# DLRM tower: row transposes interleaved with the one-hot lookups, setup moved to other buffers and engines, and top layers 2 and 3 delayed into the next tile

A Trainium2 kernel in raw Bass, reviewed for correctness before it was run.

## The reference

~~~python
import numpy as np
import jax
import jax.numpy as jnp
def _softmax(x, axis=-1):
    return jax.nn.softmax(x, axis=axis)
def _gelu(x):
    return jax.nn.gelu(x, approximate=True)
def _silu(x):
    return jax.nn.silu(x)
def _sigmoid(x):
    return jax.nn.sigmoid(x)
def _layernorm(x, axis=-1, eps=1e-05):
    m = jnp.mean(x, axis=axis, keepdims=True)
    v = jnp.var(x, axis=axis, keepdims=True)
    return (x - m) / jnp.sqrt(v + eps)
def _scatter_add(tgt, idx, src, axis=0):
    return tgt.at[idx].add(src)
def _segment_sum(src, seg, n):
    return jax.ops.segment_sum(src, seg, n)
kernel_name = 'mk_dlrm_tower_d1_rec_r8_892607'
def setup_inputs(seed: int=0):
    np.random.seed(seed)
    _w = jnp.asarray
    def _rec_inputs():
        import jax
        import jax.numpy as jnp
        _tk = jax.random.key(seed)
        ids = jnp.stack([jax.random.randint(jax.random.fold_in(_tk, 200 + f), (512,), 0, v, jnp.int32) for f, v in enumerate([1000, 1250, 12500, 1250, 12500, 1000, 125000, 1000, 12500, 1250, 12500, 1000, 1250, 1250, 1250, 1250, 1250, 12500, 1000, 1250, 1000, 1250, 1000, 1000, 1000, 1000])], axis=1)
        tbl_0 = 0.05 * jax.random.normal(jax.random.fold_in(_tk, 500 + 0), (1000, 128), jnp.float32)
        tbl_1 = 0.05 * jax.random.normal(jax.random.fold_in(_tk, 500 + 1), (1250, 128), jnp.float32)
        tbl_2 = 0.05 * jax.random.normal(jax.random.fold_in(_tk, 500 + 2), (12500, 128), jnp.float32)
        tbl_3 = 0.05 * jax.random.normal(jax.random.fold_in(_tk, 500 + 3), (1250, 128), jnp.float32)
        tbl_4 = 0.05 * jax.random.normal(jax.random.fold_in(_tk, 500 + 4), (12500, 128), jnp.float32)
        tbl_5 = 0.05 * jax.random.normal(jax.random.fold_in(_tk, 500 + 5), (1000, 128), jnp.float32)
        tbl_6 = 0.05 * jax.random.normal(jax.random.fold_in(_tk, 500 + 6), (125000, 128), jnp.float32)
        tbl_7 = 0.05 * jax.random.normal(jax.random.fold_in(_tk, 500 + 7), (1000, 128), jnp.float32)
        tbl_8 = 0.05 * jax.random.normal(jax.random.fold_in(_tk, 500 + 8), (12500, 128), jnp.float32)
        tbl_9 = 0.05 * jax.random.normal(jax.random.fold_in(_tk, 500 + 9), (1250, 128), jnp.float32)
        tbl_10 = 0.05 * jax.random.normal(jax.random.fold_in(_tk, 500 + 10), (12500, 128), jnp.float32)
        tbl_11 = 0.05 * jax.random.normal(jax.random.fold_in(_tk, 500 + 11), (1000, 128), jnp.float32)
        tbl_12 = 0.05 * jax.random.normal(jax.random.fold_in(_tk, 500 + 12), (1250, 128), jnp.float32)
        tbl_13 = 0.05 * jax.random.normal(jax.random.fold_in(_tk, 500 + 13), (1250, 128), jnp.float32)
        tbl_14 = 0.05 * jax.random.normal(jax.random.fold_in(_tk, 500 + 14), (1250, 128), jnp.float32)
        tbl_15 = 0.05 * jax.random.normal(jax.random.fold_in(_tk, 500 + 15), (1250, 128), jnp.float32)
        tbl_16 = 0.05 * jax.random.normal(jax.random.fold_in(_tk, 500 + 16), (1250, 128), jnp.float32)
        tbl_17 = 0.05 * jax.random.normal(jax.random.fold_in(_tk, 500 + 17), (12500, 128), jnp.float32)
        tbl_18 = 0.05 * jax.random.normal(jax.random.fold_in(_tk, 500 + 18), (1000, 128), jnp.float32)
        tbl_19 = 0.05 * jax.random.normal(jax.random.fold_in(_tk, 500 + 19), (1250, 128), jnp.float32)
        tbl_20 = 0.05 * jax.random.normal(jax.random.fold_in(_tk, 500 + 20), (1000, 128), jnp.float32)
        tbl_21 = 0.05 * jax.random.normal(jax.random.fold_in(_tk, 500 + 21), (1250, 128), jnp.float32)
        tbl_22 = 0.05 * jax.random.normal(jax.random.fold_in(_tk, 500 + 22), (1000, 128), jnp.float32)
        tbl_23 = 0.05 * jax.random.normal(jax.random.fold_in(_tk, 500 + 23), (1000, 128), jnp.float32)
        tbl_24 = 0.05 * jax.random.normal(jax.random.fold_in(_tk, 500 + 24), (1000, 128), jnp.float32)
        tbl_25 = 0.05 * jax.random.normal(jax.random.fold_in(_tk, 500 + 25), (1000, 128), jnp.float32)
        _rk = jax.random.fold_in(_tk, 7)
        r_dense_features = -0.000520686 + 1.00062 * jax.random.normal(jax.random.fold_in(_rk, 101), (512, 128), jnp.float32)
        W_top1 = 0.0405887 * jax.random.normal(jax.random.fold_in(_tk, 801), (607, 512), jnp.float32)
        W_top2 = 0.0441942 * jax.random.normal(jax.random.fold_in(_tk, 802), (512, 256), jnp.float32)
        W_top3 = 0.0625 * jax.random.normal(jax.random.fold_in(_tk, 803), (256, 1), jnp.float32)
        b_top1 = jnp.zeros((512,), jnp.float32)
        b_top2 = jnp.zeros((256,), jnp.float32)
        return (r_dense_features, ids, tbl_0, tbl_1, tbl_2, tbl_3, tbl_4, tbl_5, tbl_6, tbl_7, tbl_8, tbl_9, tbl_10, tbl_11, tbl_12, tbl_13, tbl_14, tbl_15, tbl_16, tbl_17, tbl_18, tbl_19, tbl_20, tbl_21, tbl_22, tbl_23, tbl_24, tbl_25, W_top1, b_top1, W_top2, b_top2, W_top3)
    r_dense_features, ids, tbl_0, tbl_1, tbl_2, tbl_3, tbl_4, tbl_5, tbl_6, tbl_7, tbl_8, tbl_9, tbl_10, tbl_11, tbl_12, tbl_13, tbl_14, tbl_15, tbl_16, tbl_17, tbl_18, tbl_19, tbl_20, tbl_21, tbl_22, tbl_23, tbl_24, tbl_25, W_top1, b_top1, W_top2, b_top2, W_top3 = _rec_inputs()
    def _L0_rec_setup():
        import jax, jax.numpy as jnp
        import numpy as np
        NUM_SPARSE = 26
        EMBED_DIM = 128
        BATCH = 2048
        key = jax.random.key(seed)
        k1, k2 = jax.random.split(key)
        dense_features = jax.random.normal(k1, (BATCH, EMBED_DIM), dtype=jnp.float32)
        sparse_features = jax.random.normal(k2, (BATCH, NUM_SPARSE, EMBED_DIM), dtype=jnp.float32)
        return {'dense_features': dense_features, 'sparse_features': sparse_features}
    _L0_rec_all = _L0_rec_setup()
    _L0_rec_in = {k: v for k, v in _L0_rec_all.items() if k in ()}
    del _L0_rec_all
    return {'r_dense_features': r_dense_features, 'ids': ids, 'tbl_0': tbl_0, 'tbl_1': tbl_1, 'tbl_2': tbl_2, 'tbl_3': tbl_3, 'tbl_4': tbl_4, 'tbl_5': tbl_5, 'tbl_6': tbl_6, 'tbl_7': tbl_7, 'tbl_8': tbl_8, 'tbl_9': tbl_9, 'tbl_10': tbl_10, 'tbl_11': tbl_11, 'tbl_12': tbl_12, 'tbl_13': tbl_13, 'tbl_14': tbl_14, 'tbl_15': tbl_15, 'tbl_16': tbl_16, 'tbl_17': tbl_17, 'tbl_18': tbl_18, 'tbl_19': tbl_19, 'tbl_20': tbl_20, 'tbl_21': tbl_21, 'tbl_22': tbl_22, 'tbl_23': tbl_23, 'tbl_24': tbl_24, 'tbl_25': tbl_25, 'W_top1': W_top1, 'b_top1': b_top1, 'W_top2': W_top2, 'b_top2': b_top2, 'W_top3': W_top3}
def reference(r_dense_features, ids, tbl_0, tbl_1, tbl_2, tbl_3, tbl_4, tbl_5, tbl_6, tbl_7, tbl_8, tbl_9, tbl_10, tbl_11, tbl_12, tbl_13, tbl_14, tbl_15, tbl_16, tbl_17, tbl_18, tbl_19, tbl_20, tbl_21, tbl_22, tbl_23, tbl_24, tbl_25, W_top1, b_top1, W_top2, b_top2, W_top3):
    import jax
    import jax.numpy as jnp
    def _L0_rec_ref(dense_features, sparse_features):
        import jax, jax.numpy as jnp
        import numpy as np
        NUM_SPARSE = 26
        EMBED_DIM = 128
        BATCH = 2048
        F = NUM_SPARSE + 1
        combined = jnp.concatenate([dense_features[:, None, :], sparse_features], axis=1)
        interactions = jnp.einsum('bfd,bgd->bfg', combined, combined)
        iu, ju = jnp.triu_indices(F, k=1)
        interactions_flat = interactions[:, iu, ju]
        return jnp.concatenate([dense_features, interactions_flat], axis=1)
    e = jnp.stack([tbl_0[ids[:, 0]], tbl_1[ids[:, 1]], tbl_2[ids[:, 2]], tbl_3[ids[:, 3]], tbl_4[ids[:, 4]], tbl_5[ids[:, 5]], tbl_6[ids[:, 6]], tbl_7[ids[:, 7]], tbl_8[ids[:, 8]], tbl_9[ids[:, 9]], tbl_10[ids[:, 10]], tbl_11[ids[:, 11]], tbl_12[ids[:, 12]], tbl_13[ids[:, 13]], tbl_14[ids[:, 14]], tbl_15[ids[:, 15]], tbl_16[ids[:, 16]], tbl_17[ids[:, 17]], tbl_18[ids[:, 18]], tbl_19[ids[:, 19]], tbl_20[ids[:, 20]], tbl_21[ids[:, 21]], tbl_22[ids[:, 22]], tbl_23[ids[:, 23]], tbl_24[ids[:, 24]], tbl_25[ids[:, 25]]], axis=1)
    z = _L0_rec_ref(r_dense_features, e)
    z = z.reshape(z.shape[0], -1)
    h = jnp.concatenate([z, r_dense_features], axis=1)
    h = jnp.maximum(h @ W_top1 + b_top1, 0.0)
    h = jnp.maximum(h @ W_top2 + b_top2, 0.0)
    y = h @ W_top3
    return y
_drawn_inputs = setup_inputs
def setup_inputs(seed=0):
    import zlib
    import numpy as np
    out = dict(_drawn_inputs(seed))
    spreads = {'b_top1': (0.0, 0.1), 'b_top2': (0.0, 0.1)}
    factors = {}
    for name, (base, spread) in spreads.items():
        noise = np.random.default_rng([zlib.crc32(name.encode()), seed]).standard_normal(out[name].shape)
        drawn = base * np.exp(spread * noise) if base else spread * noise
        out[name] = jnp.asarray(drawn.astype(out[name].dtype))
    for name, factor in factors.items():
        out[name] = (out[name] * factor).astype(out[name].dtype)
    return out
~~~

## The kernel before

This version passed the check below.

~~~python
import concourse.bass as bass
from concourse import mybir
from contextlib import ExitStack
fp32 = mybir.dt.float32
fp32r = mybir.dt.float32r
int32 = mybir.dt.int32
ALU = mybir.AluOpType
ACT = mybir.ActivationFunctionType
P = 128
D = 128
TABLES = 26
F = TABLES + 1
TILES = 4
BATCH = TILES * P
ONE_HOT = [18, 20, 22, 23, 24, 25, 0]
ROWS = 1000
CH = 8
RP = ROWS // CH
GATHER = [i for i in range(TABLES) if i not in ONE_HOT]
NG = len(GATHER)
GROUPS = [(2, 1, 4), (6, 1, 4), (10, 1, 4), (14, 1, 4), (18, 2, 3)]
GROUP_AT = [sum(n for _, _, n in GROUPS[:g]) for g in range(len(GROUPS))]
assert [f + s * i for f, s, n in GROUPS for i in range(n)] == [i + 1 for i in GATHER]
Q = 32
SPG = 4
GB = 7
GROUPS_PER_ROUND = 16
ROUNDS = P // (SPG * GROUPS_PER_ROUND)
ROW_BUFS = 3
N1, N2 = 512, 256
C1, C2 = N1 // P, N2 // P
PAIRS = F * (F - 1) // 2
PAIR_LOADS = sum(((f + 1) % GB > 0) + (-(-(f + 1) // GB) < SPG) for f in range(F - 1))
def pair_row(f, g):
    return D + f * F - f * (f + 1) // 2 + g - f - 1
def load_pairs(sp, f, w_pairs, w_top1, loaded):
    k, g0 = divmod(f + 1, GB)
    loads = 0
    if g0:
        n = min(GB, F - GB * k) - g0
        r = pair_row(f, f + 1)
        sp.dma_start(w_pairs[Q * k + f:Q * k + f + 1, g0:g0 + n, :],
                     w_top1[r:r + n, :].rearrange("(o g) n -> o g n", o=1)).then_inc(loaded, 16)
        k += 1
        loads += 1
    if k < SPG:
        r = pair_row(f, GB * k)
        sp.dma_start(w_pairs[Q * k + f:P:Q, :, :],
                     w_top1[r:r + GB * (SPG - k), :].rearrange("(k g) n -> k g n", g=GB)).then_inc(loaded, 16)
        loads += 1
    return loads
def dlrm_tower(nc, A, out):
    ctx = ExitStack()
    with ctx:
        def sb(name, shape, dt=fp32):
            return ctx.enter_context(nc.sbuf_tensor(name, shape, dt))
        def sem(name):
            return ctx.enter_context(nc.semaphore(name))
        ids = sb("ids_i", [P, TILES * TABLES], int32)
        ids_f = sb("ids_f", [P, TILES * TABLES])
        ids_T = sb("ids_T", [TABLES, BATCH], fp32r)
        ident = sb("ident", [P, P])
        ident_r = sb("ident_r", [TABLES, TABLES], fp32r)
        row_of = sb("row_of", [P, CH])
        dense = sb("dense", [P, TILES, D])
        dense_T = sb("dense_T", [D, TILES, P])
        rows = sb("rows", [P, NG, ROW_BUFS, D])
        feat = sb("feat", [D, TILES, P, Q])
        RAWS, SPLITS = 3, 2
        table = sb("table", [RP, RAWS, CH * D])
        table_hi = sb("table_hi", [RP, SPLITS, CH * D], fp32r)
        table_lo = sb("table_lo", [RP, SPLITS, CH * D], fp32r)
        ids_all = sb("ids_all", [P, SPLITS, BATCH])
        one_hot = sb("one_hot", [RP, SPLITS, CH, BATCH], fp32r)
        pairs = sb("pairs", [P, GB, TILES, SPG, P // SPG])
        w_pairs = sb("w_pairs", [P, GB, N1])
        w_dense = sb("w_dense", [P, 2, N1])
        w2 = sb("w2", [P, C1, N2])
        rows8 = sb("rows8", [C1 + 2 * C2, P])
        cols8 = sb("cols8", [P, C1 + 2 * C2])
        h1 = sb("h1", [P, C1, P])
        h2 = sb("h2", [P, C2, P])
        y = sb("y", [1, BATCH])
        ps_gram = ctx.enter_context(nc.psum_tensor("ps_gram", [P, GROUPS_PER_ROUND, P], fp32))
        ps_x = [ctx.enter_context(nc.psum_tensor(f"ps_x{b}", [P, 512], fp32)) for b in range(2)]
        ps_l = [ctx.enter_context(nc.psum_tensor(f"ps_l{b}", [P, 512], fp32)) for b in range(2)]
        s_ids = sem("s_ids")
        s_small = sem("s_small")
        s_dense = sem("s_dense")
        s_w1 = sem("s_w1")
        s_wd = sem("s_wd")
        s_w2 = sem("s_w2")
        s_raw = [sem(f"s_raw{b}") for b in range(RAWS)]
        s_rows = [[sem(f"s_rows{t}_{g}") for g in range(len(GROUPS))] for t in range(TILES)]
        s_out = sem("s_out")
        s_memz = sem("s_memz")
        s_ident = sem("s_ident")
        s_zero = sem("s_zero")
        s_idsf = sem("s_idsf")
        s_idsT = sem("s_idsT")
        s_bc = sem("s_bc")
        s_hi = sem("s_hi")
        s_lo = sem("s_lo")
        s_oh = sem("s_oh")
        s_x = sem("s_x")
        s_xfree = [sem(f"s_xfree{b}") for b in range(2)]
        s_wds = sem("s_wds")
        s_gram = sem("s_gram")
        s_pk_act = sem("s_pk_act")
        s_pk_dve = sem("s_pk_dve")
        s_l = [sem(f"s_l{b}") for b in range(2)]
        s_lfree = [sem(f"s_lfree{b}") for b in range(2)]
        uses = [("dense",)] + [("look", i) for i in range(len(ONE_HOT))]
        uses += [("rows", t, g) for t in range(TILES) for g in range(len(GROUPS))]
        use_of = {u: n for n, u in enumerate(uses)}
        def bank_of(use):
            return use_of[use] % 2
        def wait_bank(eng, use):
            n = use_of[use]
            if n >= 2:
                eng.wait_ge(s_xfree[n % 2], n // 2)
        def wait_feat(eng, t):
            n = use_of[("rows", t, len(GROUPS) - 1)]
            eng.wait_ge(s_xfree[n % 2], n // 2 + 1)
            eng.wait_ge(s_xfree[1 - n % 2], (n + 1) // 2)
        BC = [len(range(b, len(ONE_HOT), 2)) for b in range(2)]
        def l_done(b, t, layer):
            return 1 + t * (3 - b) + layer
        def l_before(b, t, layer):
            return BC[b] + l_done(b, t, layer) - 1
        def feat_fields(t, f, step, n):
            return feat[:, t, :, f:f + step * (n - 1) + 1:step].rearrange("d p f -> d f p")
        block = ctx.enter_context(nc.Block())
        @block.sync
        def _(sp):
            sp.dma_start(ids[:, :], A["ids"].rearrange("(p t) f -> p (t f)", t=TILES)).then_inc(s_ids, 16)
            sp.dma_start(dense[:, :, :], A["r_dense_features"].rearrange("(p t) d -> p t d", t=TILES))\
              .then_inc(s_dense, 16)
            sp.dma_start(rows8[0:C1, :], A["b_top1"].rearrange("(c p) -> c p", p=P)).then_inc(s_small, 16)
            sp.dma_start(rows8[C1:C1 + C2, :], A["b_top2"].rearrange("(c p) -> c p", p=P)).then_inc(s_small, 16)
            sp.dma_start(rows8[C1 + C2:C1 + 2 * C2, :], A["W_top3"].rearrange("(c p) o -> c (p o)", p=P))\
              .then_inc(s_small, 16)
            for i, tb in enumerate(ONE_HOT):
                if i >= RAWS:
                    sp.wait_ge(s_lo, i - RAWS + 1)
                sp.dma_start(table[:, i % RAWS, :], A[f"tbl_{tb}"].rearrange("(p c) d -> p (c d)", c=CH))\
                  .then_inc(s_raw[i % RAWS], 16)
                if i == RAWS - 1:
                    for half, r0 in enumerate((0, D + PAIRS)):
                        sp.dma_start(w_dense[:, half, :], A["W_top1"][r0:r0 + D, :]).then_inc(s_wd, 16)
                    sp.wait_ge(s_zero, 1)
                if i >= RAWS - 1:
                    n = len(ONE_HOT) - RAWS + 1
                    for f in range(i - RAWS + 1, F - 1, n):
                        load_pairs(sp, f, w_pairs, A["W_top1"], s_w1)
            sp.dma_start(w2[:, :, :], A["W_top2"].rearrange("(c p) n -> p c n", p=P)).then_inc(s_w2, 16)
            sp.wait_ge(s_lfree[0], l_before(0, TILES - 1, 3) + 1)
            sp.dma_start(out.rearrange("(a b) c -> a (b c)", a=1), y[:, :]).then_inc(s_out, 16)
            sp.wait_ge(s_out, 16)
        @block.gpsimd
        def _(pool):
            pool.memset(ident[:, :], 0.0).then_inc(s_memz, 1)
            pool.wait_ge(s_memz, 1)
            pool.affine_select(out=ident[:, :], in_=ident[:, :], compare_op=ALU.not_equal, fill=1.0,
                               base=0, pattern=[[-1, P]], channel_multiplier=1).then_inc(s_ident, 1)
            pool.iota(row_of[:, :], pattern=[[1, CH]], base=0, channel_multiplier=CH,
                      allow_small_or_imprecise_dtypes=True).then_inc(s_ident, 1)
            pool.wait_ge(s_ids, 16)
            for t in range(TILES):
                if t >= ROW_BUFS:
                    pool.wait_ge(s_x, use_of[("rows", t - ROW_BUFS, len(GROUPS) - 1)] + 1)
                for g, (_, _, n) in enumerate(GROUPS):
                    for at in range(GROUP_AT[g], GROUP_AT[g] + n):
                        col = t * TABLES + GATHER[at]
                        pool.indirect_dma_start(
                            rows[:, at, t % ROW_BUFS, :], None, A[f"tbl_{GATHER[at]}"],
                            bass.IndirectOffsetOnAxis(ap=ids[:, col:col + 1], axis=0),
                        ).then_inc(s_rows[t][g], 16)
        def evac_rows(eng, copy, t, g):
            f, step, n = GROUPS[g]
            use = ("rows", t, g)
            eng.wait_ge(s_x, use_of[use] + 1)
            src = ps_x[bank_of(use)][:, 0:n * P].rearrange("d (f p) -> d f p", p=P)
            copy(feat_fields(t, f, step, n), src).then_inc(s_xfree[bank_of(use)], 1)
        def pack(eng, copy, t, h, quadrants, done):
            eng.wait_ge(s_gram, ROUNDS * t + h + 1)
            for j in quadrants:
                for k in range(SPG):
                    n = min(GB, F - GB * k)
                    m = GROUPS_PER_ROUND
                    src = ps_gram[Q * j:Q * j + Q, :, F * j + GB * k:F * j + GB * k + n]
                    last = copy(pairs[Q * k:Q * k + Q, 0:n, t, j, m * h:m * h + m],
                                src.rearrange("f m g -> f g m"))
            last.then_inc(done, 1)
        @block.scalar
        def _(act):
            def copy(dst, src):
                return act.activation(dst, src, ACT.Copy)
            act.wait_ge(s_ident, 1)
            copy(ident_r[:, :], ident[0:TABLES, 0:TABLES]).then_inc(s_idsT, 1)
            act.wait_ge(s_l[0], 1)
            copy(cols8[:, :], ps_l[0][:, 0:C1 + 2 * C2]).then_inc(s_lfree[0], 1)
            act.wait_ge(s_l[1], 1)
            copy(ids_T[:, :], ps_l[1][0:TABLES, :]).then_inc(s_lfree[1], 1)
            def ids_out(i):
                act.wait_ge(s_bc, i + 1)
                if i >= SPLITS:
                    act.wait_ge(s_oh, CH * (i - SPLITS + 1))
                copy(ids_all[:, i % SPLITS, :], ps_l[i % 2][:, :]).then_inc(s_lfree[i % 2], 1)
            def split_hi(i):
                act.wait_ge(s_raw[i % RAWS], 16 * (i // RAWS + 1))
                if i >= SPLITS:
                    act.wait_ge(s_x, use_of[("look", i - SPLITS)] + 1)
                copy(table_hi[:, i % SPLITS, :], table[:, i % RAWS, :]).then_inc(s_hi, 1)
            def looked_out(i):
                use = ("look", i)
                act.wait_ge(s_x, use_of[use] + 1)
                dst = feat[:, :, :, ONE_HOT[i] + 1]
                copy(dst, ps_x[bank_of(use)][:, :].rearrange("d (t p) -> d t p", t=TILES))\
                    .then_inc(s_xfree[bank_of(use)], 1)
            ids_out(0)
            split_hi(0)
            ids_out(1)
            split_hi(1)
            for i in range(len(ONE_HOT)):
                if i + 2 < len(ONE_HOT):
                    ids_out(i + 2)
                looked_out(i)
                if i + 2 < len(ONE_HOT):
                    split_hi(i + 2)
            for g in range(1, len(GROUPS), 2):
                evac_rows(act, copy, 0, g)
            act.wait_ge(s_lfree[0], 1)
            for t in range(TILES):
                nxt = t + 1 < TILES
                pack(act, copy, t, 0, (2, 3), s_pk_act)
                if nxt:
                    evac_rows(act, copy, t + 1, 1)
                pack(act, copy, t, 1, (2, 3), s_pk_act)
                act.wait_ge(s_l[1], l_done(1, t, 1))
                for c in range(2):
                    last = act.activation(h1[:, 2 + c, :], ps_l[1][:, c * P:c * P + P], ACT.Relu,
                                          bias=cols8[:, 2 + c:3 + c])
                last.then_inc(s_lfree[1], 1)
                act.wait_ge(s_l[1], l_done(1, t, 2))
                act.activation(h2[:, 1, :], ps_l[1][:, 0:P], ACT.Relu,
                               bias=cols8[:, C1 + 1:C1 + 2]).then_inc(s_lfree[1], 1)
                if nxt:
                    evac_rows(act, copy, t + 1, 3)
        @block.vector
        def _(dve):
            def copy(dst, src):
                return dve.tensor_copy(dst, src)
            dve.memset(w_pairs[:, :, :], 0.0).then_inc(s_zero, 1)
            dve.wait_ge(s_ids, 16)
            copy(ids_f[:, :], ids[:, :]).then_inc(s_idsf, 1)
            dve.wait_ge(s_x, use_of[("dense",)] + 1)
            src = ps_x[0][:, :].rearrange("d (t p) -> d t p", t=TILES)
            for t in range(TILES):
                copy(dense_T[:, t, :].rearrange("d (j m) -> d j m", j=SPG),
                     src[:, t, :].rearrange("d (m j) -> d j m", j=SPG))
            copy(feat[:, :, :, 0], src)\
                .then_inc(s_xfree[0], 1)
            for i in range(len(ONE_HOT)):
                b = i % SPLITS
                dve.wait_ge(s_hi, i + 1)
                if i >= SPLITS:
                    dve.wait_ge(s_x, use_of[("look", i - SPLITS)] + 1)
                dve.tensor_tensor(table_lo[:, b, :], table[:, i % RAWS, :], table_hi[:, b, :].bitcast(fp32),
                                  ALU.subtract).then_inc(s_lo, 1)
                if i == 0:
                    dve.wait_ge(s_ident, 2)
                dve.wait_ge(s_lfree[i % 2], i // 2 + 2)
                for c in range(CH):
                    dve.tensor_scalar(one_hot[:, b, c, :], ids_all[0:RP, b, :], row_of[0:RP, c:c + 1], None,
                                      ALU.is_equal).then_inc(s_oh, 1)
                if i == 0:
                    dve.memset(feat[:, :, :, F:Q], 0.0).then_inc(s_zero, 1)
                if i == 1:
                    dve.wait_ge(s_wd, 32)
                    dve.tensor_tensor(w_dense[:, 0, :], w_dense[:, 0, :], w_dense[:, 1, :], ALU.add)\
                       .then_inc(s_wds, 1)
            for g in range(0, len(GROUPS), 2):
                evac_rows(dve, copy, 0, g)
            dve.wait_ge(s_lfree[0], 1)
            def relu(dst, src, bias):
                return dve.tensor_scalar(dst, src, bias, 0.0, ALU.add, ALU.max)
            for t in range(TILES):
                nxt = t + 1 < TILES
                pack(dve, copy, t, 0, (0, 1), s_pk_dve)
                if nxt:
                    evac_rows(dve, copy, t + 1, 0)
                pack(dve, copy, t, 1, (0, 1), s_pk_dve)
                if nxt:
                    evac_rows(dve, copy, t + 1, 2)
                dve.wait_ge(s_l[0], l_done(0, t, 1))
                for c in range(2):
                    last = relu(h1[:, c, :], ps_l[0][:, c * P:c * P + P], cols8[:, c:c + 1])
                last.then_inc(s_lfree[0], 1)
                dve.wait_ge(s_l[0], l_done(0, t, 2))
                relu(h2[:, 0, :], ps_l[0][:, 0:P], cols8[:, C1:C1 + 1]).then_inc(s_lfree[0], 1)
                dve.wait_ge(s_l[0], l_done(0, t, 3))
                dst = y[:, :].rearrange("o (m j t) -> o t j m", j=SPG, t=TILES)[:, t, :, :]
                copy(dst, ps_l[0][0:1, 0:P].rearrange("o (j m) -> o j m", j=SPG)).then_inc(s_lfree[0], 1)
                if nxt:
                    evac_rows(dve, copy, t + 1, 4)
        @block.tensor
        def _(pe):
            pe.wait_ge(s_ident, 1)
            pe.wait_ge(s_dense, 16)
            for t in range(TILES):
                last = pe.transpose(ps_x[0][:, t * P:t * P + P], dense[:, t, :], ident[:, :])
            last.then_inc(s_x, 1)
            pe.wait_ge(s_idsf, 1)
            for t in range(TILES):
                last = pe.transpose(ps_l[1][0:TABLES, t * P:t * P + P],
                                    ids_f[:, t * TABLES:t * TABLES + TABLES], ident[:, :])
            last.then_inc(s_l[1], 1)
            pe.wait_ge(s_small, 48)
            pe.transpose(ps_l[0][:, 0:C1 + 2 * C2], rows8[:, :], ident[0:C1 + 2 * C2, 0:C1 + 2 * C2])\
              .then_inc(s_l[0], 1)
            def broadcast_ids(i):
                if i == 0:
                    pe.wait_ge(s_idsT, 1)
                    pe.wait_ge(s_lfree[1], 1)
                pe.wait_ge(s_lfree[i % 2], i // 2 + 1)
                tb = ONE_HOT[i]
                pe.matmul(ps_l[i % 2][:, :], ident_r[:, tb:tb + 1].to_broadcast([TABLES, P]), ids_T[:, :],
                          start=True, stop=True).then_inc(s_bc, 1)
            def lookup(i):
                b = i % SPLITS
                use = ("look", i)
                wait_bank(pe, use)
                pe.wait_ge(s_lo, i + 1)
                for c in range(CH):
                    pe.wait_ge(s_oh, CH * i + c + 1)
                    for part in (table_hi, table_lo):
                        last = pe.matmul(ps_x[bank_of(use)][:, :], part[:, b, c * D:c * D + D],
                                         one_hot[:, b, c, :], start=(c == 0 and part is table_hi),
                                         stop=(c == CH - 1 and part is table_lo))
                last.then_inc(s_x, 1)
            def transpose_rows(t, g):
                use = ("rows", t, g)
                wait_bank(pe, use)
                pe.wait_ge(s_rows[t][g], 16 * GROUPS[g][2])
                for n in range(GROUPS[g][2]):
                    last = pe.transpose(ps_x[bank_of(use)][:, n * P:n * P + P],
                                        rows[:, GROUP_AT[g] + n, t % ROW_BUFS, :], ident[:, :])
                last.then_inc(s_x, 1)
            def grams(t, h):
                r = ROUNDS * t + h
                if h == 0:
                    wait_feat(pe, t)
                if r >= 1:
                    pe.wait_ge(s_pk_act, r)
                    pe.wait_ge(s_pk_dve, r)
                for m in range(GROUPS_PER_ROUND):
                    at = (h * GROUPS_PER_ROUND + m) * SPG
                    samples = feat[:, t, at:at + SPG, :]
                    last = pe.matmul(ps_gram[:, m, 0:SPG * F], samples.rearrange("d s f -> d (s f)"),
                                     samples[:, :, 0:F], start=True, stop=True)
                last.then_inc(s_gram, 1)
            def layer1(t):
                if t == 0:
                    pe.wait_ge(s_wds, 1)
                    pe.wait_ge(s_w1, 16 * PAIR_LOADS)
                pe.wait_ge(s_pk_act, ROUNDS * (t + 1))
                pe.wait_ge(s_pk_dve, ROUNDS * (t + 1))
                for c in range(C1):
                    b = c // 2
                    if c % 2 == 0:
                        pe.wait_ge(s_lfree[b], l_before(b, t, 1))
                    o = ps_l[b][:, (c % 2) * P:(c % 2) * P + P]
                    pe.matmul(o, w_dense[:, 0, c * P:c * P + P], dense_T[:, t, :], start=True, stop=False)
                    for g in range(GB):
                        kp = P if GB * (SPG - 1) + g < F else P - Q
                        last = pe.matmul(o, w_pairs[0:kp, g, c * P:c * P + P],
                                         pairs[0:kp, g, t, :, :].rearrange("p j m -> p (j m)"),
                                         start=False, stop=(g == GB - 1))
                    if c % 2:
                        last.then_inc(s_l[b], 1)
            def layer2(t):
                if t == 0:
                    pe.wait_ge(s_w2, 16)
                pe.wait_ge(s_lfree[0], l_before(0, t, 2))
                pe.wait_ge(s_lfree[1], l_before(1, t, 2))
                for m in range(C2):
                    for c in range(C1):
                        last = pe.matmul(ps_l[m][:, 0:P], w2[:, c, m * P:m * P + P], h1[:, c, :],
                                         start=(c == 0), stop=(c == C1 - 1))
                    last.then_inc(s_l[m], 1)
            def layer3(t):
                pe.wait_ge(s_lfree[0], l_before(0, t, 3))
                pe.wait_ge(s_lfree[1], l_before(1, t, 3))
                for m in range(C2):
                    last = pe.matmul(ps_l[0][0:1, 0:P], cols8[:, C1 + C2 + m:C1 + C2 + m + 1],
                                     h2[:, m, :], start=(m == 0), stop=(m == C2 - 1))
                last.then_inc(s_l[0], 1)
            broadcast_ids(0)
            broadcast_ids(1)
            for i in range(len(ONE_HOT)):
                if i + 2 < len(ONE_HOT):
                    broadcast_ids(i + 2)
                lookup(i)
            for g in range(len(GROUPS)):
                transpose_rows(0, g)
            pe.wait_ge(s_zero, 2)
            for t in range(TILES):
                nxt = t + 1 < TILES
                grams(t, 0)
                if nxt:
                    transpose_rows(t + 1, 0)
                    transpose_rows(t + 1, 1)
                grams(t, 1)
                if nxt:
                    transpose_rows(t + 1, 2)
                layer1(t)
                layer2(t)
                layer3(t)
                if nxt:
                    transpose_rows(t + 1, 3)
                    transpose_rows(t + 1, 4)
_IN = (["r_dense_features", "ids"] + [f"tbl_{i}" for i in range(TABLES)]
       + ["W_top1", "b_top1", "W_top2", "b_top2", "W_top3"])
def kernel(**inputs):
    import numpy as _np
    import concourse.bacc as _bacc
    from concourse import mybir as _mybir
    from concourse.bass_utils import run_bass_kernel_spmd as _run
    nc = _bacc.Bacc("TRN2", target_bir_lowering=False, num_devices=1)
    arrays, args = {}, {}
    for name in _IN:
        a = _np.ascontiguousarray(inputs[name])
        arrays[f"in_{name}_dram"] = a
        args[name] = nc.dram_tensor(f"in_{name}_dram", a.shape, _mybir.dt.from_np(a.dtype),
                                    kind="ExternalInput").ap()
    out = nc.dram_tensor("out_0_dram", (BATCH, 1), _mybir.dt.float32, kind="ExternalOutput").ap()
    dlrm_tower(nc, args, out)
    r = _run(nc, [arrays], core_ids=[0])
    return r.results[0]["out_0_dram"]
~~~

## The change

The change shortens the serial start-up and fills PE idle time. The first seven groups of gathered rows are transposed between the seven one-hot lookups, and the later groups follow an `AFTER` schedule. The id and bias transposes move to `ps_gram` so that both `ps_l` banks are free at once. Dense evacuation and zeroing of the pad fields move to ScalarE, while layers 2 and 3 of tile t run during tile t+1's gram rounds.

~~~diff
--- before.py
+++ after.py
@@ -26,8 +26,9 @@
 GB = 7
 GROUPS_PER_ROUND = 16
 ROUNDS = P // (SPG * GROUPS_PER_ROUND)
 ROW_BUFS = 3
+AFTER = [(1, 1, 1), (1, 2, 2), (1, 2, 2), (0, 0, 0)]
 N1, N2 = 512, 256
 C1, C2 = N1 // P, N2 // P
 PAIRS = F * (F - 1) // 2
 PAIR_LOADS = sum(((f + 1) % GB > 0) + (-(-(f + 1) // GB) < SPG) for f in range(F - 1))
@@ -61,8 +62,9 @@
         ids_T = sb("ids_T", [TABLES, BATCH], fp32r)
         ident = sb("ident", [P, P])
         ident_r = sb("ident_r", [TABLES, TABLES], fp32r)
         row_of = sb("row_of", [P, CH])
+        zero = sb("zero", [P, 1])
         dense = sb("dense", [P, TILES, D])
         dense_T = sb("dense_T", [D, TILES, P])
         rows = sb("rows", [P, NG, ROW_BUFS, D])
         feat = sb("feat", [D, TILES, P, Q])
@@ -95,10 +97,13 @@
         s_out = sem("s_out")
         s_memz = sem("s_memz")
         s_ident = sem("s_ident")
         s_zero = sem("s_zero")
+        s_pad = sem("s_pad")
         s_idsf = sem("s_idsf")
+        s_set = sem("s_set")
         s_idsT = sem("s_idsT")
+        s_cols = sem("s_cols")
         s_bc = sem("s_bc")
         s_hi = sem("s_hi")
         s_lo = sem("s_lo")
         s_oh = sem("s_oh")
@@ -109,10 +114,14 @@
         s_pk_act = sem("s_pk_act")
         s_pk_dve = sem("s_pk_dve")
         s_l = [sem(f"s_l{b}") for b in range(2)]
         s_lfree = [sem(f"s_lfree{b}") for b in range(2)]
-        uses = [("dense",)] + [("look", i) for i in range(len(ONE_HOT))]
-        uses += [("rows", t, g) for t in range(TILES) for g in range(len(GROUPS))]
+        order = [("rows", t, g) for t in range(TILES) for g in range(len(GROUPS))]
+        early = order[:len(ONE_HOT)]
+        uses = [("dense",)]
+        for i, u in enumerate(early):
+            uses += [("look", i), u]
+        uses += order[len(early):]
         use_of = {u: n for n, u in enumerate(uses)}
         def bank_of(use):
             return use_of[use] % 2
         def wait_bank(eng, use):
@@ -124,32 +133,35 @@
             eng.wait_ge(s_xfree[n % 2], n // 2 + 1)
             eng.wait_ge(s_xfree[1 - n % 2], (n + 1) // 2)
         BC = [len(range(b, len(ONE_HOT), 2)) for b in range(2)]
         def l_done(b, t, layer):
-            return 1 + t * (3 - b) + layer
+            return t * (3 - b) + layer
         def l_before(b, t, layer):
             return BC[b] + l_done(b, t, layer) - 1
         def feat_fields(t, f, step, n):
             return feat[:, t, :, f:f + step * (n - 1) + 1:step].rearrange("d p f -> d f p")
         block = ctx.enter_context(nc.Block())
         @block.sync
         def _(sp):
+            def load_table(i):
+                sp.dma_start(table[:, i % RAWS, :], A[f"tbl_{ONE_HOT[i]}"].rearrange("(p c) d -> p (c d)", c=CH))\
+                  .then_inc(s_raw[i % RAWS], 16)
             sp.dma_start(ids[:, :], A["ids"].rearrange("(p t) f -> p (t f)", t=TILES)).then_inc(s_ids, 16)
+            load_table(0)
             sp.dma_start(dense[:, :, :], A["r_dense_features"].rearrange("(p t) d -> p t d", t=TILES))\
               .then_inc(s_dense, 16)
             sp.dma_start(rows8[0:C1, :], A["b_top1"].rearrange("(c p) -> c p", p=P)).then_inc(s_small, 16)
             sp.dma_start(rows8[C1:C1 + C2, :], A["b_top2"].rearrange("(c p) -> c p", p=P)).then_inc(s_small, 16)
             sp.dma_start(rows8[C1 + C2:C1 + 2 * C2, :], A["W_top3"].rearrange("(c p) o -> c (p o)", p=P))\
               .then_inc(s_small, 16)
-            for i, tb in enumerate(ONE_HOT):
+            for i in range(1, len(ONE_HOT)):
                 if i >= RAWS:
                     sp.wait_ge(s_lo, i - RAWS + 1)
-                sp.dma_start(table[:, i % RAWS, :], A[f"tbl_{tb}"].rearrange("(p c) d -> p (c d)", c=CH))\
-                  .then_inc(s_raw[i % RAWS], 16)
+                load_table(i)
                 if i == RAWS - 1:
                     for half, r0 in enumerate((0, D + PAIRS)):
                         sp.dma_start(w_dense[:, half, :], A["W_top1"][r0:r0 + D, :]).then_inc(s_wd, 16)
-                    sp.wait_ge(s_zero, 1)
+                    sp.wait_ge(s_zero, 2)
                 if i >= RAWS - 1:
                     n = len(ONE_HOT) - RAWS + 1
                     for f in range(i - RAWS + 1, F - 1, n):
                         load_pairs(sp, f, w_pairs, A["W_top1"], s_w1)
@@ -175,8 +187,19 @@
                         pool.indirect_dma_start(
                             rows[:, at, t % ROW_BUFS, :], None, A[f"tbl_{GATHER[at]}"],
                             bass.IndirectOffsetOnAxis(ap=ids[:, col:col + 1], axis=0),
                         ).then_inc(s_rows[t][g], 16)
+        after, at = {}, len(early)
+        for t in range(TILES):
+            for step in range(3):
+                n = min(AFTER[t][step], len(order) - at)
+                after[t, step] = order[at:at + n]
+                at += n
+        assert at == len(order)
+        def rows_out(eng, copy, groups):
+            for u in groups:
+                if (order.index(u) % 2 == 0) == (eng is nc.vector):
+                    evac_rows(eng, copy, *u[1:])
         def evac_rows(eng, copy, t, g):
             f, step, n = GROUPS[g]
             use = ("rows", t, g)
             eng.wait_ge(s_x, use_of[use] + 1)
@@ -195,14 +218,18 @@
         @block.scalar
         def _(act):
             def copy(dst, src):
                 return act.activation(dst, src, ACT.Copy)
+            def zero_pads(t):
+                act.activation(feat[:, t:t + 2, :, F:Q].rearrange("d t p f -> d (t p) f"),
+                               zero[:, :].unsqueeze(2).to_broadcast([D, 2 * P, Q - F]), ACT.Copy)\
+                   .then_inc(s_pad, 1)
+            act.wait_ge(s_zero, 1)
+            zero_pads(0)
             act.wait_ge(s_ident, 1)
             copy(ident_r[:, :], ident[0:TABLES, 0:TABLES]).then_inc(s_idsT, 1)
-            act.wait_ge(s_l[0], 1)
-            copy(cols8[:, :], ps_l[0][:, 0:C1 + 2 * C2]).then_inc(s_lfree[0], 1)
-            act.wait_ge(s_l[1], 1)
-            copy(ids_T[:, :], ps_l[1][0:TABLES, :]).then_inc(s_lfree[1], 1)
+            act.wait_ge(s_set, 1)
+            copy(ids_T[:, :], ps_gram[0:TABLES, 0:TILES, :]).then_inc(s_idsT, 1)
             def ids_out(i):
                 act.wait_ge(s_bc, i + 1)
                 if i >= SPLITS:
                     act.wait_ge(s_oh, CH * (i - SPLITS + 1))
@@ -221,124 +248,137 @@
             ids_out(0)
             split_hi(0)
             ids_out(1)
             split_hi(1)
+            act.wait_ge(s_x, 1)
+            src = ps_x[0][:, :].rearrange("d (t p) -> d t p", t=TILES)
+            for t in range(TILES):
+                copy(dense_T[:, t, :].rearrange("d (j m) -> d j m", j=SPG),
+                     src[:, t, :].rearrange("d (m j) -> d j m", j=SPG))
+            copy(feat[:, :, :, 0], src).then_inc(s_xfree[0], 1)
+            act.wait_ge(s_set, 2)
+            copy(cols8[:, :], ps_gram[:, SPG, 0:C1 + 2 * C2]).then_inc(s_cols, 1)
             for i in range(len(ONE_HOT)):
                 if i + 2 < len(ONE_HOT):
                     ids_out(i + 2)
                 looked_out(i)
                 if i + 2 < len(ONE_HOT):
                     split_hi(i + 2)
-            for g in range(1, len(GROUPS), 2):
-                evac_rows(act, copy, 0, g)
-            act.wait_ge(s_lfree[0], 1)
-            for t in range(TILES):
-                nxt = t + 1 < TILES
+                evac_rows(act, copy, *early[i][1:])
+                if i == 0:
+                    zero_pads(2)
+            act.wait_ge(s_cols, 1)
+            def layer2_out(t):
+                act.wait_ge(s_l[1], l_done(1, t, 2))
+                act.activation(h2[:, 1, :], ps_l[1][:, 0:P], ACT.Relu,
+                               bias=cols8[:, C1 + 1:C1 + 2]).then_inc(s_lfree[1], 1)
+            for t in range(TILES):
                 pack(act, copy, t, 0, (2, 3), s_pk_act)
-                if nxt:
-                    evac_rows(act, copy, t + 1, 1)
+                if t:
+                    layer2_out(t - 1)
+                rows_out(act, copy, after[t, 0])
                 pack(act, copy, t, 1, (2, 3), s_pk_act)
+                rows_out(act, copy, after[t, 1])
                 act.wait_ge(s_l[1], l_done(1, t, 1))
                 for c in range(2):
                     last = act.activation(h1[:, 2 + c, :], ps_l[1][:, c * P:c * P + P], ACT.Relu,
                                           bias=cols8[:, 2 + c:3 + c])
                 last.then_inc(s_lfree[1], 1)
-                act.wait_ge(s_l[1], l_done(1, t, 2))
-                act.activation(h2[:, 1, :], ps_l[1][:, 0:P], ACT.Relu,
-                               bias=cols8[:, C1 + 1:C1 + 2]).then_inc(s_lfree[1], 1)
-                if nxt:
-                    evac_rows(act, copy, t + 1, 3)
+                rows_out(act, copy, after[t, 2])
+            layer2_out(TILES - 1)
         @block.vector
         def _(dve):
             def copy(dst, src):
                 return dve.tensor_copy(dst, src)
-            dve.memset(w_pairs[:, :, :], 0.0).then_inc(s_zero, 1)
+            dve.memset(zero[:, :], 0.0).then_inc(s_zero, 1)
+            half = GB // 2 + 1
+            dve.memset(w_pairs[:, 0:half, :], 0.0)
             dve.wait_ge(s_ids, 16)
             copy(ids_f[:, :], ids[:, :]).then_inc(s_idsf, 1)
-            dve.wait_ge(s_x, use_of[("dense",)] + 1)
-            src = ps_x[0][:, :].rearrange("d (t p) -> d t p", t=TILES)
-            for t in range(TILES):
-                copy(dense_T[:, t, :].rearrange("d (j m) -> d j m", j=SPG),
-                     src[:, t, :].rearrange("d (m j) -> d j m", j=SPG))
-            copy(feat[:, :, :, 0], src)\
-                .then_inc(s_xfree[0], 1)
-            for i in range(len(ONE_HOT)):
+            dve.memset(w_pairs[:, half:GB, :], 0.0).then_inc(s_zero, 1)
+            def split_lo(i):
                 b = i % SPLITS
                 dve.wait_ge(s_hi, i + 1)
                 if i >= SPLITS:
                     dve.wait_ge(s_x, use_of[("look", i - SPLITS)] + 1)
                 dve.tensor_tensor(table_lo[:, b, :], table[:, i % RAWS, :], table_hi[:, b, :].bitcast(fp32),
                                   ALU.subtract).then_inc(s_lo, 1)
-                if i == 0:
-                    dve.wait_ge(s_ident, 2)
-                dve.wait_ge(s_lfree[i % 2], i // 2 + 2)
+            def compare_ids(i):
+                b = i % SPLITS
+                dve.wait_ge(s_lfree[i % 2], i // 2 + 1)
+                if i >= SPLITS:
+                    dve.wait_ge(s_x, use_of[("look", i - SPLITS)] + 1)
                 for c in range(CH):
                     dve.tensor_scalar(one_hot[:, b, c, :], ids_all[0:RP, b, :], row_of[0:RP, c:c + 1], None,
                                       ALU.is_equal).then_inc(s_oh, 1)
-                if i == 0:
-                    dve.memset(feat[:, :, :, F:Q], 0.0).then_inc(s_zero, 1)
-                if i == 1:
-                    dve.wait_ge(s_wd, 32)
-                    dve.tensor_tensor(w_dense[:, 0, :], w_dense[:, 0, :], w_dense[:, 1, :], ALU.add)\
-                       .then_inc(s_wds, 1)
-            for g in range(0, len(GROUPS), 2):
-                evac_rows(dve, copy, 0, g)
-            dve.wait_ge(s_lfree[0], 1)
+            dve.wait_ge(s_ident, 2)
+            compare_ids(0)
+            split_lo(0)
+            for i in range(1, len(ONE_HOT)):
+                split_lo(i)
+                compare_ids(i)
+            dve.wait_ge(s_wd, 32)
+            dve.tensor_tensor(w_dense[:, 0, :], w_dense[:, 0, :], w_dense[:, 1, :], ALU.add).then_inc(s_wds, 1)
+            dve.wait_ge(s_cols, 1)
             def relu(dst, src, bias):
                 return dve.tensor_scalar(dst, src, bias, 0.0, ALU.add, ALU.max)
-            for t in range(TILES):
-                nxt = t + 1 < TILES
+            def layer2_out(t):
+                dve.wait_ge(s_l[0], l_done(0, t, 2))
+                relu(h2[:, 0, :], ps_l[0][:, 0:P], cols8[:, C1:C1 + 1]).then_inc(s_lfree[0], 1)
+            def layer3_out(t):
+                dve.wait_ge(s_l[0], l_done(0, t, 3))
+                dst = y[:, :].rearrange("o (m j t) -> o t j m", j=SPG, t=TILES)[:, t, :, :]
+                copy(dst, ps_l[0][0:1, 0:P].rearrange("o (j m) -> o j m", j=SPG)).then_inc(s_lfree[0], 1)
+            for t in range(TILES):
                 pack(dve, copy, t, 0, (0, 1), s_pk_dve)
-                if nxt:
-                    evac_rows(dve, copy, t + 1, 0)
+                if t:
+                    layer2_out(t - 1)
+                rows_out(dve, copy, after[t, 0])
                 pack(dve, copy, t, 1, (0, 1), s_pk_dve)
-                if nxt:
-                    evac_rows(dve, copy, t + 1, 2)
+                if t:
+                    layer3_out(t - 1)
+                rows_out(dve, copy, after[t, 1])
                 dve.wait_ge(s_l[0], l_done(0, t, 1))
                 for c in range(2):
                     last = relu(h1[:, c, :], ps_l[0][:, c * P:c * P + P], cols8[:, c:c + 1])
                 last.then_inc(s_lfree[0], 1)
-                dve.wait_ge(s_l[0], l_done(0, t, 2))
-                relu(h2[:, 0, :], ps_l[0][:, 0:P], cols8[:, C1:C1 + 1]).then_inc(s_lfree[0], 1)
-                dve.wait_ge(s_l[0], l_done(0, t, 3))
-                dst = y[:, :].rearrange("o (m j t) -> o t j m", j=SPG, t=TILES)[:, t, :, :]
-                copy(dst, ps_l[0][0:1, 0:P].rearrange("o (j m) -> o j m", j=SPG)).then_inc(s_lfree[0], 1)
-                if nxt:
-                    evac_rows(dve, copy, t + 1, 4)
+                rows_out(dve, copy, after[t, 2])
+            layer2_out(TILES - 1)
+            layer3_out(TILES - 1)
         @block.tensor
         def _(pe):
             pe.wait_ge(s_ident, 1)
+            pe.wait_ge(s_idsf, 1)
+            for t in range(TILES):
+                last = pe.transpose(ps_gram[0:TABLES, t, :], ids_f[:, t * TABLES:t * TABLES + TABLES], ident[:, :])
+            last.then_inc(s_set, 1)
             pe.wait_ge(s_dense, 16)
             for t in range(TILES):
                 last = pe.transpose(ps_x[0][:, t * P:t * P + P], dense[:, t, :], ident[:, :])
             last.then_inc(s_x, 1)
-            pe.wait_ge(s_idsf, 1)
-            for t in range(TILES):
-                last = pe.transpose(ps_l[1][0:TABLES, t * P:t * P + P],
-                                    ids_f[:, t * TABLES:t * TABLES + TABLES], ident[:, :])
-            last.then_inc(s_l[1], 1)
-            pe.wait_ge(s_small, 48)
-            pe.transpose(ps_l[0][:, 0:C1 + 2 * C2], rows8[:, :], ident[0:C1 + 2 * C2, 0:C1 + 2 * C2])\
-              .then_inc(s_l[0], 1)
             def broadcast_ids(i):
                 if i == 0:
-                    pe.wait_ge(s_idsT, 1)
-                    pe.wait_ge(s_lfree[1], 1)
-                pe.wait_ge(s_lfree[i % 2], i // 2 + 1)
+                    pe.wait_ge(s_idsT, 2)
+                if i >= 2:
+                    pe.wait_ge(s_lfree[i % 2], i // 2)
                 tb = ONE_HOT[i]
                 pe.matmul(ps_l[i % 2][:, :], ident_r[:, tb:tb + 1].to_broadcast([TABLES, P]), ids_T[:, :],
                           start=True, stop=True).then_inc(s_bc, 1)
             def lookup(i):
                 b = i % SPLITS
                 use = ("look", i)
                 wait_bank(pe, use)
-                pe.wait_ge(s_lo, i + 1)
-                for c in range(CH):
-                    pe.wait_ge(s_oh, CH * i + c + 1)
-                    for part in (table_hi, table_lo):
-                        last = pe.matmul(ps_x[bank_of(use)][:, :], part[:, b, c * D:c * D + D],
-                                         one_hot[:, b, c, :], start=(c == 0 and part is table_hi),
-                                         stop=(c == CH - 1 and part is table_lo))
+                pe.wait_ge(s_hi, i + 1)
+                steps = [(c, part) for c in range(CH) for part in (table_hi, table_lo)]
+                if i == 0:
+                    steps = [(c, part) for part in (table_hi, table_lo) for c in range(CH)]
+                for n, (c, part) in enumerate(steps):
+                    if part is table_hi:
+                        pe.wait_ge(s_oh, CH * i + c + 1)
+                    elif c == 0:
+                        pe.wait_ge(s_lo, i + 1)
+                    last = pe.matmul(ps_x[bank_of(use)][:, :], part[:, b, c * D:c * D + D],
+                                     one_hot[:, b, c, :], start=(n == 0), stop=(n == len(steps) - 1))
                 last.then_inc(s_x, 1)
             def transpose_rows(t, g):
                 use = ("rows", t, g)
                 wait_bank(pe, use)
@@ -350,8 +390,12 @@
             def grams(t, h):
                 r = ROUNDS * t + h
                 if h == 0:
                     wait_feat(pe, t)
+                    if t % 2 == 0:
+                        pe.wait_ge(s_pad, t // 2 + 1)
+                if r == 0:
+                    pe.wait_ge(s_cols, 1)
                 if r >= 1:
                     pe.wait_ge(s_pk_act, r)
                     pe.wait_ge(s_pk_dve, r)
                 for m in range(GROUPS_PER_ROUND):
@@ -381,12 +425,13 @@
                         last.then_inc(s_l[b], 1)
             def layer2(t):
                 if t == 0:
                     pe.wait_ge(s_w2, 16)
-                pe.wait_ge(s_lfree[0], l_before(0, t, 2))
-                pe.wait_ge(s_lfree[1], l_before(1, t, 2))
                 for m in range(C2):
                     for c in range(C1):
+                        if m == 0 and c % 2 == 0:
+                            b = c // 2
+                            pe.wait_ge(s_lfree[b], l_before(b, t, 2))
                         last = pe.matmul(ps_l[m][:, 0:P], w2[:, c, m * P:m * P + P], h1[:, c, :],
                                          start=(c == 0), stop=(c == C1 - 1))
                     last.then_inc(s_l[m], 1)
             def layer3(t):
@@ -397,30 +442,32 @@
                                      h2[:, m, :], start=(m == 0), stop=(m == C2 - 1))
                 last.then_inc(s_l[0], 1)
             broadcast_ids(0)
             broadcast_ids(1)
+            pe.wait_ge(s_small, 48)
+            pe.transpose(ps_gram[:, SPG, 0:C1 + 2 * C2], rows8[:, :], ident[0:C1 + 2 * C2, 0:C1 + 2 * C2])\
+              .then_inc(s_set, 1)
             for i in range(len(ONE_HOT)):
                 if i + 2 < len(ONE_HOT):
                     broadcast_ids(i + 2)
                 lookup(i)
-            for g in range(len(GROUPS)):
-                transpose_rows(0, g)
-            pe.wait_ge(s_zero, 2)
-            for t in range(TILES):
-                nxt = t + 1 < TILES
+                transpose_rows(*early[i][1:])
+            for t in range(TILES):
                 grams(t, 0)
-                if nxt:
-                    transpose_rows(t + 1, 0)
-                    transpose_rows(t + 1, 1)
+                if t:
+                    layer2(t - 1)
+                for u in after[t, 0]:
+                    transpose_rows(*u[1:])
                 grams(t, 1)
-                if nxt:
-                    transpose_rows(t + 1, 2)
+                if t:
+                    layer3(t - 1)
+                for u in after[t, 1]:
+                    transpose_rows(*u[1:])
                 layer1(t)
-                layer2(t)
-                layer3(t)
-                if nxt:
-                    transpose_rows(t + 1, 3)
-                    transpose_rows(t + 1, 4)
+                for u in after[t, 2]:
+                    transpose_rows(*u[1:])
+            layer2(TILES - 1)
+            layer3(TILES - 1)
 _IN = (["r_dense_features", "ids"] + [f"tbl_{i}" for i in range(TABLES)]
        + ["W_top1", "b_top1", "W_top2", "b_top2", "W_top3"])
 def kernel(**inputs):
     import numpy as _np
~~~

## The check

The check is the build for the chip, then a run in the instruction-level simulator with its race detector on. The run must end, and the outputs must be finite and agree with the reference within bounds. The ways it can end:

A. it passes
B. a data race: two accesses to the same memory (SBUF, PSUM or DRAM) that nothing orders, a PSUM bank conflict among them
C. a semaphore race: a wait that different increments can meet, or an increment or clear that is not ordered with a wait and can change what the wait sees
D. deadlock or hang: instructions wait on each other for ever, whether the build finds the cycle, the simulator stops, or the run times out
E. NaN or inf turns up in an output or on the way
F. wrong values: finite, but they differ from the reference by more than the check allows
G. a read of memory that was never written or still holds another tile's data, or an access out of bounds
H. the build refuses the kernel: no space, an operand or instruction that the hardware rules do not allow, or a check of the builder such as low-precision accumulation
I. the chip stops the program with an error

## The review, before the run

**Bank rotation of `ps_x`.** The new `uses` list is dense=0, look0=1, rows(0,0)=2, look1=3, and so on to rows(0,4)=10, look5=11, rows(1,0)=12, look6=13, rows(1,1)=14, rows(1,2)=15, up to rows(3,4)=27. `wait_bank` asks for `n // 2` frees, which still equals the earlier uses of that bank. Increments of each `s_xfree` are chained through PE waits, although ACT and DVE both contribute to bank 0. Safe.

**`feat` before the grams (least trust).** `wait_feat` is unchanged and takes its counts from the last rows use of the tile. Previously rows(0,4) was use 12, after every lookup, so the counts covered all of them. Now rows(0,4) is use 10, and `wait_feat(pe, 0)` asks for `s_xfree[0] >= 6` and `s_xfree[1] >= 5`. The second count covers look0 to look4 only.

Each lookup fills its field for all four tiles: `dst = feat[:, :, :, ONE_HOT[i] + 1]`. Look5 is covered indirectly, because `lookup(6)` (use 13) waits for `s_xfree[1] >= 6`.

Look6 writes field 1 of tile 0, and nothing before `grams(0, 0)` waits for that write:
- `transpose_rows(1, 1)` (use 14) waits for `s_xfree[0] >= 7`. This is the evacuation of use 12, which ACT performs before `looked_out(6)`.
- `s_pad >= 1` and `s_cols >= 1` were both signalled earlier on ACT.
- The `s_pk_act` wait starts only at r=1, so `grams(0, 1)` is ordered but `grams(0, 0)` is not.

PE therefore reads `feat[:, 0, 0:64, 1]`, as stationary and moving operand, unordered with ACT's copy. Four fp32 transposes stand between `lookup(6)` and the gram. The copy may finish in time and the values may look right, but that is timing rather than ordering. If PE got there first, it would read unwritten bytes. Tile 1 is sound: n=17 gives 9 and 9, covering uses 0 to 17.

**Lookup pipeline.** `ids_out(i)` waits for `s_oh >= 8*(i-1)`. `compare_ids(i)` waits for `s_lfree[i%2] >= i//2+1` and for look i-2. `split_hi` and `split_lo` wait for look i-2, and raw tables wait on `s_lo`. Counts match and there is no cycle.

**Setup in `ps_gram`.** The ids use bank 0 and the biases bank 1. `grams` at r=0 waits for `s_cols`, which follows both ACT copies. `s_idsT` reaches 2. Safe.

**Zero fills.** `s_zero` reaches 2 after both `w_pairs` memsets in DVE order. `s_pad` 1 covers tiles 0 and 1; 2 covers tiles 2 and 3. Safe.

**Delayed layers.** `l_done` drops its setup offset, and the order on `s_l[0]` stays L1, L2, L3. With BC=(4,3), layer1(0) waits for 4 and 3, layer2(0) for 5 and 4, layer3(0) for 6 and 5, and layer1(1) for 7 and 5. The output waits for 16 = 4+12. PE order protects `h1` and `h2`: layer2(t-1) precedes layer1(t), and layer3(t-2) precedes layer2(t-1). Safe.

**`AFTER`.** 3+5+5 = 13, and 7+13 = 20. Order parity equals bank parity, so DVE drains bank 0 and ACT bank 1. Tracing waits through t=3 finds no cycle. This relies on `eng is nc.vector` being an identity match.

**Gather reuse.** Tile 3 waits for `s_x >= 11`, after all tile 0 transposes. Safe.

**Build.** SBUF comes to about 206 KiB per partition by count, under the roughly 208 KiB that the Trainium skill's SBUF page calls usable. `copy(ids_T[:, :], ps_gram[0:TABLES, 0:TILES, :])` pairs a 2-D output with a 3-D input of 512 elements each; a strict shape check could object. The broadcast of `zero` looks legal.

**Numerics.** Hi/lo accumulation over 16 matmuls is unchanged, and reordering in lookup 0 is harmless.

Chances: A 7%, B 76%, C 2%, D 4%, E 1%, F 1%, G 3%, H 6%, I 0%.

Forecast: B.

## The result

The version read memory that it had not written, or went out of bounds.

~~~text
RuntimeError: Attempt to read data for sbuf tensor feat (id: 16) accessed memory that's partially uninitialized
~~~

## The repair

A later version passed the same check. Against the failing version:

~~~diff
--- before.py
+++ after.py
@@ -129,7 +129,7 @@
             if n >= 2:
                 eng.wait_ge(s_xfree[n % 2], n // 2)
         def wait_feat(eng, t):
-            n = use_of[("rows", t, len(GROUPS) - 1)]
+            n = max(use_of[("rows", t, len(GROUPS) - 1)], use_of[("look", len(ONE_HOT) - 1)])
             eng.wait_ge(s_xfree[n % 2], n // 2 + 1)
             eng.wait_ge(s_xfree[1 - n % 2], (n + 1) // 2)
         BC = [len(range(b, len(ONE_HOT), 2)) for b in range(2)]
~~~

## Why

**The fault.** `grams(0, 0)` reads all 32 fields of `feat` for the first 64 samples of tile 0, and the wait in front of it does not cover the last lookup. Its wait takes its counts from the tile's last row group:

`n = use_of[("rows", t, len(GROUPS) - 1)]`

In the version before, every lookup came earlier in `uses` (uses 1 to 7) than rows(0,4), which was use 12. Waiting for everything up to that use covered the lookups too. The change interleaves them with `uses += [("look", i), u]` and leaves `wait_feat` as it was. The list is now dense 0, look0 1, rows(0,0) 2, and so on to look4 9, rows(0,4) 10, look5 11, rows(1,0) 12, look6 13, rows(1,1) 14.

For t = 0 this gives n = 10, so PE waits for `s_xfree[0]` at 6 and `s_xfree[1]` at 5. All seven lookups use bank 1. Five frees there mean look0 to look4. Look5 is covered elsewhere, because `lookup(6)`, as use 13, waits in `wait_bank` for `s_xfree[1]` at 6. Look6 is covered by nothing.

Look6 is table 0 (`ONE_HOT[6]`), so ACT writes field 1 with `dst = feat[:, :, :, ONE_HOT[i] + 1]`. That is the only writer of field 1 in tile 0.

**Order of events.** In PE's code, `lookup(6)` comes first, then `transpose_rows(1, 1)`, then `grams(0, 0)`. The transposes wait for `s_xfree[0]` at 7, which ACT signals when it evacuates rows(1,0), before `looked_out(6)` in ACT's code. `s_pad` at 1 and `s_cols` at 1 are also signalled earlier on ACT. The wait on `s_pk_act` applies only for r >= 1.

So PE could start the first gram while ACT's copy of look6 was still pending. The matmul's operand, `feat[:, t, at:at + SPG, :]`, then held written fields beside a field 1 with no data. That fits the message: `feat` "partially uninitialized".

**The repair.** The single changed line takes the later of the two uses:

`n = max(use_of[("rows", t, len(GROUPS) - 1)], use_of[("look", len(ONE_HOT) - 1)])`

For t = 0, n becomes 13, and the waits become `s_xfree[1]` at 7 and `s_xfree[0]` at 7. The seventh free of bank 1 is exactly ACT's copy of look6, since the next use of that bank, rows(1,2), is transposed only after `grams(0, 0)`. The count of 7 on bank 0 was already met through `transpose_rows(1, 1)` and adds nothing.

For t = 1 the last row group is use 17, above 13, and later tiles are higher still, so their waits do not change.

This is a cure. It adds the missing edge from the last write to the first read, and the wait cannot hang, because `looked_out(6)` needs from PE only work that precedes the gram in PE's code. The rest of the large change (setup in `ps_gram`, `s_pad`, the delayed layers, `AFTER`) stands untouched in the version that passes.

**Not settled.** The message names the tensor but neither the instruction nor the field. Field 1 of tile 0 follows from the counts and from a repair that alters only tile 0's wait. Whether the race detector would have reported the same pair, had the copy landed first, was not run.

## On a chip

Yes, it can do harm: nothing orders PE's read after ACT's write, so the gram could take whatever bytes lay in field 1 and give wrong interactions for table 0 in some samples, with no error that anything shown would raise. This rests on the code's semaphore counts and on the Trainium skill's page "Trainium Architecture — The Big Picture", which says that engines run in parallel and synchronise only through semaphores; no chip run is shown.

## The review in hindsight

The review named the cause exactly: `wait_feat` at 6 and 5, look6 uncovered, field 1 of tile 0 read by `grams(0, 0)`. It chose another letter, B, and gave G 3%.

The step that went wrong is the choice between the letters. "The copy may finish in time and the values may look right, but that is timing rather than ordering" is true, but the chances then took that order as the likely one without putting numbers on it. The next sentence, "If PE got there first, it would read unwritten bytes", stated the actual outcome and got only 3%.

Two things in view bore on that outcome. `looked_out(6)` is the first and only write of that field in tile 0, so an early read meets unwritten memory rather than old data. ACT can start that copy only when `lookup(6)` has finished, and it moves 512 elements per partition. By the Trainium skill's page "ScalarE: Activation LUTs", 186 ns plus 0.833 ns per element is about 0.61 µs. PE had only four 128-column transposes to do meanwhile, unless the gathers held it up. Nothing shown times an fp32 transpose, so this makes an early read plausible but does not settle which engine comes first.

## What to carry to other kernels

When work is reordered in a shared rotation, recompute every wait that stands for "all inputs are ready" through the position of one chosen item. That item may no longer be the last one. List each writer of the buffer with its new position, and check that the waits cover every one of them.
If the uncovered write is the first to its bytes, an early read can be reported as uninitialised memory rather than as a race, so compare how much work each engine has left before choosing between the two.
